# A change to a kernel

A Trainium2 kernel in raw Bass. Each change is traced through the code before it is run; then its result is given, and at the end why.

## The inputs

The reference program's inputs, by name, type and shape:

~~~text
x: float32 [8, 256, 256]
ctx_1024: float32 [8, 256, 256]
fside_Bx1xSxS2_0: float32 [8, 1, 256, 256]
L0_attn_in_proj_w: float32 [256, 1288]
L0_attn_conv_weight: float32 [768, 1, 4]
L0_attn_conv_bias: float32 [768]
L0_attn_dt_bias: float32 [8]
L0_attn_A_log: float32 [8]
L0_attn_D_param: float32 [8]
L0_attn_norm_weight: float32 [512]
L0_attn_out_proj_w: float32 [512, 256]
L0_xattn_Wq: float32 [1024, 256]
L0_xattn_Wk: float32 [1024, 256]
L0_xattn_Wv: float32 [1024, 256]
L0_xattn_Wo: float32 [256, 1024]
L0_ffn_g1: float32 [256]
L0_ffn_g2: float32 [256]
L0_ffn_wq: float32 [256, 256]
L0_ffn_wk: float32 [256, 64]
L0_ffn_wv: float32 [256, 64]
L0_ffn_wo: float32 [256, 256]
L0_ffn_gate: float32 [256, 4]
L0_ffn_w1: float32 [4, 256, 768]
L0_ffn_w2: float32 [4, 768, 256]
L0_ffn_w3: float32 [4, 256, 768]
~~~

## The kernel

This version passes the check below. Parts that the changes do not touch are left out, as marked.

~~~python
from contextlib import ExitStack
import numpy as np
import concourse.bass as bass
from concourse import mybir
F32 = mybir.dt.float32
I32 = mybir.dt.int32
FR = mybir.dt.float32r
ALU = mybir.AluOpType
ACT = mybir.ActivationFunctionType
AX_X = mybir.AxisListType.X
P = 128
B, S, D = 8, 256, 256
KD = D // P
TOK = B * S
GT = 4
NG = TOK // (P * GT)
GN = GT * P
QT = S // P
DI, NST, NH, HD, TAPS = 512, 128, 8, 64, 4
# ... lines 20 to 24 left out
XI = XH * XD
ET = XI // P
# ... lines 27 to 33 stand in the diff
HT = HID // P
NEG = -1e30
C_ID, C_UPTO, C_AFTER, C_CAUSAL, C_ROW, C_LOW = 0, 128, 256, 384, 640, 644
# ... lines 37 to 39 left out
NT = TOK // P
SLOTS = 2 * NT + NE - 1
SW = SLOTS + SLOTS % 2
def constants():
    c = np.zeros((P, C_ALL), np.float32)
    i = np.arange(P)
    c[:, C_ID:C_ID + P] = np.eye(P)
# ... lines 47 to 53 stand in the diff
    c[:, C_TOK:C_TOK + NT] = np.arange(NT)[None, :] * P + i[:, None]
    c[:, C_LEFT:C_LEFT + NT] = TOK - c[:, C_TOK:C_TOK + NT]
    return c
def rope_tables():
    inv = (1.0 / np.float32(10000.0) ** (np.arange(0, AD, 2, dtype=np.float32) / np.float32(AD))).astype(np.float32)
# ... lines 59 to 61 left out
def semaphores(nc, ctx, stage, names):
    return {n: ctx.enter_context(nc.semaphore(f"{stage}_{n}")) for n in names.split()}
# ... lines 64 to 66 left out
def split_matmul(pe, out, a, b, start, stop):
    (ah, al), (bh, bl) = a, b
    pe.matmul(out, ah, bl, start=start, stop=False)
    pe.matmul(out, al, bh, start=False, stop=False)
    return pe.matmul(out, ah, bh, start=False, stop=stop)
# ... lines 72 to 80 left out
    def link(self, ins):
        self.then(ins)
        self.sync()
# ... lines 84 to 90 left out
def root_seed(dve, ch, out, tmp):
    scaled, _, t = tmp
# ... lines 93 to 99 left out
    ch.link(dve.scalar_tensor_tensor(out=out, in0=q, scalar=-FIRST_TERM, in1=scaled, op0=ALU.add, op1=ALU.mult))
# ... lines 101 to 103 left out
    ch.link(dve.scalar_tensor_tensor(out=q, in0=q, scalar=1.0 / 0.375 ** 2, in1=t, op0=ALU.mult, op1=ALU.mult))
    ch.link(dve.scalar_tensor_tensor(out=p, in0=q, scalar=-10.0 / 3, in1=q, op0=ALU.add, op1=ALU.mult))
    ch.link(dve.scalar_tensor_tensor(out=out, in0=p, scalar=5.0, in1=out, op0=ALU.add, op1=ALU.mult))
# ... lines 107 to 126 left out
    for _ in range(n):
        pe.matmul(bank[:].rearrange("p (a b) -> p a b", b=P), K["identr"][:],
                  K["identr"][:].unsqueeze(1).to_broadcast([P, GN // P, P]), start=True, stop=True)
def part_high(act, out, psum, scale=None):
    if scale is None:
        return act.activation(out, psum, ACT.Copy)
    return act.activation(out, psum, ACT.Identity, scale=scale)
def part_low(dve, out, psum, high, scale=None):
    return dve.scalar_tensor_tensor(out=out, in0=psum, scalar=1.0 if scale is None else scale,
                                    in1=high.bitcast(F32), op0=ALU.mult, op1=ALU.subtract)
# ... lines 137 to 143 left out
def load_weights(nc, ctx, I, W, RAWS, K, XN, ps, stored):
# ... lines 145 to 147 left out
    for n in LATE:
        s[f"{n}_in"] = ctx.enter_context(nc.semaphore(f"w_{n}_in"))
    CONV, GATE = slice(DI, PROJ), slice(0, DI)
    with ExitStack() as own:
        st, mv, rstd, nt = (own.enter_context(nc.sbuf_tensor(f"w_{n}", shape, F32)) for n, shape in
# ... lines 153 to 158 left out
        def _(sp):
            sp.dma_start(XN[:], I["x"][0]).then_inc(s["x_in"], 16)
            sp.dma_start(raw[:, :, CONV], I["win"][:, :, CONV]).then_inc(s["win_conv_in"], 16)
# ... lines 162 to 168 stand in the diff
        def _(pe):
            pe.wait_ge(s["const_in"], 16)
            transposes_in(pe, xn, K["const"][:, C_ID:C_ID + P], ps, KD, s["x_normed"], s["x_turned"])
        @block.scalar
        def _(act):
            act.dma_start(K["const"][:], I["const"][:, 0:C_N]).then_inc(s["const_in"], 16)
            for n in ("rope", "taps", "tapb", "nw", "g1", "g2", "dtb", "alog", "dpar"):
                act.dma_start(K[n][:], I[n]).then_inc(s["small_in"], 16)
# ... lines 177 to 188 left out
        def _(dve):
# ... lines 190 to 206 left out
def project_values(pe, bank, n, context, W):
    t, half = n // 2, n % 2
    for k in range(KD):
        ins = split_matmul(pe, bank[:], [x[:, k, t * P:(t + 1) * P] for x in context],
                           [w[:, k, half * 512:(half + 1) * 512] for w in W["wv"]], k == 0, k == KD - 1)
# ... lines 212 to 220 left out
def project_dt(pe, bank, K, W):
    for k in range(KD):
        ins = split_matmul(pe, bank[0:NH, :], [w[:, k, PROJ - NH:PROJ] for w in W["win"]],
                           (K["uh"][:, k, :], K["ul"][:, k, :]), k == 0, k == KD - 1)
    return ins
def project_conv(pe, bank, n, K, W):
    w0 = DI + ORDER[n] * P
    for k in range(KD):
        ins = split_matmul(pe, bank[:], [w[:, k, w0:w0 + P] for w in W["win"]],
                           (K["uh"][:, k, :], K["ul"][:, k, :]), k == 0, k == KD - 1)
    return ins
def project_gate(pe, bank, t, K, W):
    for k in range(KD):
        ins = split_matmul(pe, bank[:], (K["uh"][:, k, t * P:(t + 1) * P], K["ul"][:, k, t * P:(t + 1) * P]),
                           [w[:, k, 0:DI] for w in W["win"]], k == 0, k == KD - 1)
    return ins
def stage_mamba(nc, ctx, g, I, W, RAWS, K, XN, XG, CX, ps, s, w, last):
    with ExitStack() as own:
        def sb(name, shape, dt=F32):
            return own.enter_context(nc.sbuf_tensor(f"a_{name}{g}", shape, dt))
# ... lines 241 to 262 left out
        ident = K["const"][:, C_ID:C_ID + P]
        upto, after = K["const"][:, C_UPTO:C_UPTO + P], K["const"][:, C_AFTER:C_AFTER + P]
        AHEAD = 2 if g else 0
# ... lines 266 to 462 left out
            def squares(t):
                act.wait_ge(s["y_gated"], t + 1)
                if t:
                    act.wait_ge(s["y_squares"], t)
                act.activation(sq, y[:, t % 2, :], ACT.Square, accum_out=ss[:, t:t + 1]).then_inc(s["y_squares"], 1)
# ... lines 468 to 609 left out
def stage_cross(nc, ctx, g, W, RAWS, K, XN, XG, CX, KL, ps, s, w, last):
    with ExitStack() as own:
        def sb(name, shape, dt=F32):
            return own.enter_context(nc.sbuf_tensor(f"b_{name}{g}", shape, dt))
# ... lines 614 to 624 left out
        AHEAD, PB = 3, 4
        pp = sb("pp", [P, PB, QT, S])
        nm, sums, rc = sb("nm", [P, PB, QT]), sb("sums", [P, PB, QT]), sb("rc", [P, PB, QT])
        pt = sb("pt", [P, 2, 2 * S])
        first_heads = sb("first_heads", [P, 2, ET // 2, GN], FR)
        PJ, S2, T2, O2 = (ps[0], ps[3]), ps[1:3], ps[4:6], ps[6:8]
        ident = K["const"][:, C_ID:C_ID + P]
        NU = ET * 2
        NHD = 2 * NU
        NV = GT * 2
        RB = [bank[:, i * D:(i + 1) * D] for bank in PJ for i in range(QT)]
# ... lines 636 to 682 left out
            def normalise(n):
                pool.wait_ge(s["sums_inverted"], n + 1)
                pool.tensor_tensor(pp[:, n % PB], pp[:, n % PB], rc[:, n % PB].unsqueeze(2).to_broadcast([P, QT, S]),
                                   ALU.mult).then_inc(s["probs_normalised"], 1)
# ... lines 687 to 711 left out
            def scores(n):
                u, hp = n // 2, n % 2
                j, b = u // 2, u % 2
                if b == 0 and hp == 0:
                    pe.wait_ge(MQ[j % 2], 32 * (j // 2 + 1))
                    pe.wait_ge(MK[j % 2], 64 * (j // 2 + 1))
                    pe.wait_ge(ML[j % 2], 64 * (j // 2 + 1))
                if n >= 2:
                    pe.wait_ge(s["scores_masked"], 2 * (n - 1))
                for qt in range(QT):
                    out = S2[n % 2][:, qt * S:(qt + 1) * S]
                    pe.matmul(out, qst[:, j % 2, hp, tokens(b, qt)], klst[j % 2][:, hp, b * S:(b + 1) * S],
                              start=True, stop=False)
                    ins = pe.matmul(out, qst[:, j % 2, hp, tokens(b, qt)], kst[:, j % 2, hp, b * S:(b + 1) * S],
                                    start=False, stop=True)
                ins.then_inc(s["scores_ready"], 1)
# ... lines 728 to 738 left out
            def values(u):
                j, b = u // 2, u % 2
                for hp in range(2):
                    pe.wait_ge(PT[hp], u + 1)
                if u >= 2:
                    pe.wait_ge(s["heads_low"], u - 1)
                for kt in range(QT):
                    for hp, rows in enumerate(own_rows):
                        ins = pe.matmul(O2[u % 2][rows, 0:S], va[:, b * QT + kt, 2 * j + hp, :],
                                        pt[:, hp, kt * S:(kt + 1) * S], start=kt == 0, stop=kt == QT - 1)
                ins.then_inc(s["values_ready"], 1)
# ... lines 750 to 799 left out
        def _(act):
# ... lines 801 to 806 left out
            def place(j, which):
                act.wait_ge(s["qk_projected"], projected(j, which))
                if which == 0:
                    if j >= 2:
                        act.wait_ge(s["scores_ready"], 4 * (j - 1))
                    for hp, r in enumerate(own_rows):
                        ins = act.activation(qst[r, j % 2, hp, :], bank_of(j, which)[r, :], ACT.Copy)
                    ins.then_inc(s["q_high"], 1)
                else:
                    if j:
                        act.wait_ge(MK[(j - 1) % 2], 64 * ((j - 1) // 2 + 1))
                        act.wait_ge(s["k_low"], j)
                    act.activation(kh[:], bank_of(j, which)[:], ACT.Copy).then_inc(s["k_high"], 1)
# ... lines 820 to 843 left out
            for n in range(2 * NU + 4):
                if n < NHD:
                    for qt in range(QT):
                        act.wait_ge(s["scores_masked"], 2 * n + qt + 1)
                        act.activation(pp[:, n % PB, qt, :], pp[:, n % PB, qt, :], ACT.Exp, bias=nm[:, n % PB, qt:qt + 1],
                                       scale=-1.0, accum_out=sums[:, n % PB, qt:qt + 1]).then_inc(s["probs_exp"], 1)
# ... lines 850 to 853 left out
                if n >= AHEAD and n - AHEAD < NHD and (n - AHEAD) % 2 == 0:
                    place_probs(n - AHEAD)
                if n >= 5 and n % 2 == 1:
                    high((n - 5) // 2)
# ... lines 858 to 864 stand in the diff
        def _(dve):
            ch = Chain(dve, s["chain"])
            def place_v(n):
                t, half, bank = n // 2, n % 2, ps[n % 4]
# ... lines 869 to 880 left out
            def invert(n):
                dve.wait_ge(s["probs_exp"], 2 * (n + 1))
                dve.reciprocal(rc[:, n % PB], sums[:, n % PB]).then_inc(s["sums_inverted"], 1)
            def place(n):
                dve.wait_ge(s["probs_turned"], n + 1)
                if n >= 2:
                    dve.wait_ge(s["values_ready"], n // 2)
                dve.tensor_copy(pt[:, 1, :], T2[1][:]).then_inc(s["probs_placed_by_vector"], 1)
# ... lines 889 to 930 left out
                dve.tensor_tensor(XG[:, t, :], XG[:, t, :], RB[t], ALU.add).then_inc(s["residual_added"], 1)
# ... lines 932 to 936 left out
def stage_attention(nc, ctx, g, I, W, K, XN, XG, RAW, rows_of, ps, s, weights_in, last):
    weights, at_rows, at_out = rows_of
    with ExitStack() as own:
# ... lines 940 to 949 stand in the diff
        nt, nt2, roots = sb("nt", [P, 3, GT]), sb("nt2", [P, 3, 2, GT]), sb("roots", [P, 2, GT])
        rstd, scale = roots[:, 0], roots[:, 1]
        mv = K["moments"]
        ln = sb("ln", [P, GT, D])
# ... lines 954 to 975 stand in the diff
        RB = (*SB, OB[0])
        NHD = 2 * AH
        PER = 2 * REP
        NEXT = (NHD - 10, NHD - 6)
        block = own.enter_context(nc.Block())
# ... lines 981 to 997 stand in the diff
        def _(sp):
            sp.dma_start(XN[:], I["x"][(g + 1) % NG]).then_inc(s["next_x_in"], 16)
            clear(sp, last)
# ... lines 1001 to 1007 left out
            sp.wait_ge(s["residual_added"], GT)
            sp.dma_start(at_out[g], XG[:]).then_inc(s["stored"], 16)
            sp.wait_ge(s["h_normed"], GT)
# ... lines 1011 to 1037 stand in the diff
            transposes_in(pe, xr, ident, TB, KD, s["y_normed"], s["y_turned"])
            keep_busy(pe, OB[1], K, 10)
            pe.wait_ge(s["y_low"], KD)
            for t in range(GT):
                for k in range(KD):
                    ins = split_matmul(pe, ps[t][:, 0:AQKV], (uh[:, k, t * P:(t + 1) * P], ul[:, k, t * P:(t + 1) * P]),
# ... lines 1044 to 1065 stand in the diff
                if i:
# ... lines 1067 to 1121 stand in the diff
                    for t in range(QT):
# ... lines 1123 to 1129 stand in the diff
            repeat_first(0)
            pe.wait_ge(s["v_copied"], 1)
            keep_busy(pe, BB, K, 6)
# ... lines 1133 to 1148 stand in the diff
                        pe.wait_ge(s["built_placed"], 3 * AKV - 3)
                        pe.wait_ge(s["next_normed"], GT)
                    else:
                        pe.wait_ge(s["next_low"], k)
# ... lines 1153 to 1179 stand in the diff
                project_conv(pe, RB[0], 1, K, W)
                project_gate(pe, RB[1], 0, K, W)
            else:
                keep_busy(pe, OB[1], K, 12)
            pe.wait_ge(s["h_normed"], GT)
            turn_half(1, xr, TB[0], s["h_turned"])
            if g < NG - 1:
                project_gate(pe, OB[0], 1, K, W).then_inc(s["next_projected"], 1)
                pe.wait_ge(s["next_projected"], 1)
        @block.scalar
        def _(act):
            for k in range(KD):
                act.wait_ge(s["y_turned"], k + 1)
# ... lines 1193 to 1272 stand in the diff
                act.wait_ge(s["h_turned"], hf + 1)
                for k in range(KD):
                    part_high(act, half(oh, hf)[:, k, :], turned(TB[1 - hf])[:, k, :], K["g2"][:, k:k + 1]).then_inc(s["h_high"], 1)
        @block.vector
        def _(dve):
# ... lines 1278 to 1296 left out
            for t in range(GT):
                dve.wait_ge(s["qkv_projected"], t + 1)
                src, a, b = halves(ps[t][:, 0:NR * AD]), halves(ra[:, t % 2]), halves(rb[:, t % 2])
                if t >= 2:
                    dve.wait_ge(s["qk_rotated"], t - 1)
                ch.then(dve.tensor_tensor(a, src, K["rope"][:, t % QT, 0, :].unsqueeze(1).unsqueeze(1)
                                          .to_broadcast([P, NR, 2, HALF]), ALU.mult))
# ... lines 1304 to 1337 stand in the diff
                        dve.wait_ge(s["next_x_in"], 16)
                    moments(dve, ch, XN[:, step, :], st[:, step, :], mvn[:, step, :])
                elif step == GT:
# ... lines 1341 to 1345 left out
                elif step == GT + 2:
                    root_last(dve, ch, rstn[:], tmp)
                else:
# ... lines 1349 to 1370 stand in the diff
                dve.tensor_tensor(ln[:, t, :], ln[:, t, :], RB[t][:, 0:D], ALU.add).then_inc(s["h_ready"], 1)
            def add_x(t):
                dve.wait_ge(s["h_ready"], t + 1)
                dve.tensor_tensor(XG[:, t, :], XG[:, t, :], ln[:, t, :], ALU.add).then_inc(s["residual_added"], 1)
            def norm(hf):
# ... lines 1376 to 1378 left out
                for t in range(hf * QT, (hf + 1) * QT):
                    dve.tensor_scalar(xr[:, t, :], ln[:, t, :], rs[:, t:t + 1], float(D) ** 0.5,
                                      ALU.mult, ALU.mult).then_inc(s["h_normed"], 1)
            def low(hf):
                dve.wait_ge(s["h_high"], (hf + 1) * KD)
                for k in range(KD):
                    part_low(dve, half(ol, hf)[:, k, :], turned(TB[1 - hf])[:, k, :], half(oh, hf)[:, k, :],
# ... lines 1386 to 1393 stand in the diff
            add(3)
            add_x(1)
# ... lines 1396 to 1401 left out
def stage_experts(nc, ctx, I, K, W, RAW, normed_rows, out, at_stage, ps, s, stored):
    with ExitStack() as own:
        def sb(name, shape, dt=F32):
            return own.enter_context(nc.sbuf_tensor("e_" + name, shape, dt))
# ... lines 1406 to 1433 left out
        ident = K["const"][:, C_ID:C_ID + P]
        upto, after = K["const"][:, C_UPTO:C_UPTO + P], K["const"][:, C_AFTER:C_AFTER + P]
        low_of = K["const"][:, C_LOW:C_LOW + NE * NE].rearrange("p (e j) -> p e j", e=NE)
        LG, SUMS, LIST = ps[7], ps[6], ps[5]
        UA, UB, UC, HT0, HT1, XB, DN = ps[0], ps[1], ps[2], ps[3], ps[4], ps[5], ps[6:8]
        END = HID - MID
        gathered = [s[f"gathered_{i}"] for i in range(3)]
        PIECES = [x for e in range(NE) for x in ((0, e, 0), (0, e, 1), (1, e, 0))]
# ... lines 1442 to 1728 left out
SEM_A = ("early_masked context_high context_low v_projected next_ctx next_mask x_times_dt decay_rates decay_sums decays_masked dt_projected dt_copied dt_turned "
         "conv_done conv_projected z_projected conv_silu x_turned small_bank_read chunk_scores "
         "decays_exp z_gated decay_sums_half scores_decayed y_product x_decayed state_part "
         "state_product y_gated y_low y_turned residual_added out_projected conv_begun minus_abs_dt "
         "exp_dt y_high y_squares chunk_decays_exp logits_ready logits_copied den_inverted rates_chain chain")
SEM_B = ("probs_placed_by_scalar probs_placed_by_vector q_moved_even q_moved_odd k_moved_even k_moved_odd "
         "k_low_moved_even k_low_moved_odd q_low k_high v_placed_by_scalar v_placed_by_vector v_projected k_low qk_projected "
# ... lines 1736 to 1745 stand in the diff
         "gathered_0 gathered_1 gathered_2 x_turned x_high x_low up_first up_last up_mid first_tanh last_tanh "
         "first_silu last_silu last_ready first_ready hidden_turned hidden_high hidden_low down_ready rows_scaled scattered")
def decoder_layer(nc, I, out):
    with ExitStack() as ctx:
        def sb(name, shape, dt=F32):
            return ctx.enter_context(nc.sbuf_tensor(name, shape, dt))
        ps = [ctx.enter_context(nc.psum_tensor(f"bank{i}", [P, 512], F32)) for i in range(8)]
        K = {"const": sb("const", [P, C_N]), "g2": sb("g2", [P, KD]), "logits": sb("logits", [P, NT, NE])}
# ... lines 1754 to 1760 left out
        with ExitStack() as attn:
            sA = semaphores(nc, attn, "a", SEM_A)
            sB = semaphores(nc, attn, "b", SEM_B)
            def sb(name, shape, dt=F32):
                return attn.enter_context(nc.sbuf_tensor(name, shape, dt))
            at_weights = nc.sbuf_base
            W = {"gate": gate}
            RAWS = {"gate": nc.alloc_sbuf_tensor_at("raw_gate", [P, KD, NE], F32, offset=at_gate_low)}
# ... lines 1769 to 1780 left out
            K["identr"] = sb("identr", [P, P], FR)
# ... lines 1782 to 1808 left out
    def rows(w):
        w = _np.asarray(w)
        return w.reshape(w.shape[0] // P, P, -1).transpose(1, 0, 2)
# ... lines 1812 to 1833 left out
    I = {n: nc.dram_tensor(f"in_{n}", a.shape, F32, kind="ExternalInput").ap()
                           for n, a in ((n, arrays[f"in_{n}"]) for n in laid)}
# ... lines 1836 to 1839 left out
~~~

## The check

Each version is built for the chip and then run in the instruction-level simulator with its race detector on. The run must end, and the outputs must be finite and agree with the reference within bounds. A version can fail by a data race, a semaphore race, a deadlock, NaN or inf, wrong values, a read of memory that it has not written, or a refusal by the build. The simulator fills memory that was never written with NaN and refuses most reads of bytes that still belong to an earlier tile. The race detector takes semaphore waits and drains, with what follows from them, as order. Queue order serves between TensorE's matmuls and transposes, except in the row-tile case below; on another engine it does not order a compute instruction's write after an earlier compute instruction's read, whatever the distance. It also counts as data races, when nothing orders them, two engines on one PSUM bank and 32-partition quadrant, reads included; two matmuls from different row tiles of one tiling mode into one bank and quadrant; and two Pool instructions in which different Q7 cores both read or both write the same 16 partitions, the cores being counted from each operand's start partition. A wait on an engine's compute instruction covers its earlier compute instructions. Most reads of SBUF or PSUM bytes last written under another tensor's name are refused, padding included.

## Change 1, to the kernel above

~~~diff
--- before.py
+++ after.py
@@ -27,7 +27,6 @@
 AH, AKV, AD = 16, 4, 16
 REP = AH // AKV
 AQKV = (AH + 2 * AKV) * AD
-AVW = AD + 1
 RMS_EPS = 1.1920928955078125e-07
 NE, HID = 4, 3 * D
 UP, MID = 2 * HID, 512
@@ -47,7 +46,7 @@
     c[:, C_UPTO:C_UPTO + P] = i[:, None] <= i[None, :]
     c[:, C_AFTER:C_AFTER + P] = i[:, None] > i[None, :]
     c[:, C_CAUSAL + P:C_CAUSAL + 2 * P] = np.where(i[None, :] > i[:, None], NEG, 0.0)
-    c[:, C_ROW:C_ROW + REP] = (i[:, None] % (REP * AD)) // AD == np.arange(REP)[None, :]
+    c[:, C_ROW:C_ROW + REP] = (i[:, None] % (REP * AD)) // (2 * AD) == np.arange(REP)[None, :]
     e = np.arange(NE)
     c[:, C_LOW:C_LOW + NE * NE] = (e[None, :] < e[:, None]).reshape(1, NE * NE)
     c[:, C_IOTA:C_IOTA + P] = i
@@ -162,7 +161,13 @@
             sp.dma_start(raw[:, :, GATE], I["win"][:, :, GATE]).then_inc(s["win_gate_in"], 16)
             sp.wait_ge(s["small_in"], 144)
             for n in LATE:
-                sp.dma_start(RAWS[n][:], I[n]).then_inc(s[f"{n}_in"], 16)
+                if n == "awo":
+                    for r in range(REP):
+                        for c in range(2):
+                            sp.dma_start(RAWS[n][(2 * r + c) * AD:(2 * r + c + 1) * AD],
+                                         I[n][(c * REP + r) * AD:(c * REP + r + 1) * AD]).then_inc(s["awo_in"], 16)
+                else:
+                    sp.dma_start(RAWS[n][:], I[n]).then_inc(s[f"{n}_in"], 16)
             sp.wait_ge(s["x_in"], 16)
             sp.sem_inc(stored, 32)
         @block.tensor
@@ -858,7 +863,7 @@
                 if n % 4 == 3 and n // 4 < len(SPLIT):
                     i = n // 4
                     name, k = SPLIT[i]
-                    act.wait_ge(w[f"{name}_in"], 16)
+                    act.wait_ge(w[f"{name}_in"], 32 * REP if name == "awo" else 16)
                     act.activation(piece_of(W[name][0], name, k, SIZE[name]), piece_of(RAWS[name], name, k, SIZE[name]),
                                    ACT.Copy).then_inc(w["cross_high"], 1)
         @block.vector
@@ -940,10 +945,9 @@
         def sb(name, shape, dt=F32):
             return own.enter_context(nc.sbuf_tensor(f"c_{name}{g}", shape, dt))
         if g < NG - 1:
-            qv = sb("qv", [P, 2, REP, GN], FR)
+            qv, kv = sb("qv", [P, 2, 2, GN], FR), sb("kv", [P, 2, 2, GN], FR)
         parts = sb("parts", [P, 2 * KD * GN], FR)
         xr = sb("xr", [P, GT, D])
-        qs = parts[:].rearrange("p (t g c d) -> p t g c d", t=GT, g=AKV, c=2)
         oh, ol = (x.rearrange("p (k n) -> p k n", k=KD) for x in (parts[:, 0:KD * GN], parts[:, KD * GN:2 * KD * GN]))
         K["h"] = oh, ol
         st, mvn, rstn = sb("st", [P, GT, 6]), sb("mvn", [P, GT, 2]), sb("rstn", [P, GT])
@@ -954,22 +958,22 @@
         sq, ss, rs = sb("sq", [P, D]), sb("ss", [P, GT]), sb("rs", [P, GT])
         uh, ul = K["uh"], K["ul"]
         NR, HALF = AH + AKV, AD // 2
-        ra, rb = sb("ra", [P, 2, NR * AD]), sb("rb", [P, 2, NR * AD])
         rot = sb("rot", [P, 2, NR * AD])
         ks = sb("ks", [P, GT, AKV, 2, AD], FR)
-        v = sb("v", [P, GT, AKV, AVW])
+        v = sb("v", [P, GT, AKV, 2 * AD])
         if g == NG - 1:
-            qv = sb("qv", [P, 2, REP, GN], FR)
-        kv = sb("kv", [P, 2, 2, GN], FR)
-        qb = rot[:].rearrange("p a b -> p (a b)")[:, 0:GN]
+            qv, kv = sb("qv", [P, 2, 2, GN], FR), sb("kv", [P, 2, 2, GN], FR)
+        heads = sb("heads", [P, KD, 2, GN], FR)
+        qs = heads[:].rearrange("p k b n -> p (k b n)"), parts[:]
         kT = sb("kT", [P, GN], FR)
-        repeat = sb("repeat", [P, 2 * AKV, 2 * REP, AD], FR)
-        NB = 3
-        pp = sb("pp", [P, 4, NB * P])
-        nm = sb("nm", [P, 4, QT])
-        pt = sb("pt", [P, 4, NB * P])
-        rc = sb("rc", [P, 2, 2 * QT])
-        ot = sb("ot", [P, GT, AH * AD])
+        repeat = sb("repeat", [P, 2 * AKV, 4, AD], FR)
+        repeated = repeat[:].rearrange("p (m a) b d -> p m (a b d)", a=2)
+        AHEAD, PB, VB_, NB = 3, 5, 2 * REP, 3
+        pp = sb("pp", [P, PB, NB * P])
+        nm, sums, rc = sb("nm", [P, PB, QT]), sb("sums", [P, PB, QT]), sb("rc", [P, PB, NB])
+        pt = sb("pt", [P, VB_, NB * P])
+        spare = pt[:].rearrange("p a b -> p (a b)")
+        ra, rb = (spare[:, i * 2 * NR * AD:(i + 1) * 2 * NR * AD].rearrange("p (a b) -> p a b", a=2) for i in range(2))
         ident, identr = K["const"][:, C_ID:C_ID + P], K["identr"][:]
         causal = K["const"][:, C_CAUSAL:C_CAUSAL + QT * P]
         BB, SB, TB, OB = ps[0], ps[1:4], ps[4:6], ps[6:8]
@@ -981,17 +985,30 @@
         FIRST = 2
         KB, QB, VB = TB, (OB[0], BB), (OB[1], OB[1])
         NORM = 8
-        early = pt[:, 3, 0:QT * P]
-        def first_q(hf):
-            return early if hf == 0 else qb[:, QT * P:GN]
         def cols(hf):
             return slice(hf * QT * P, (hf + 1) * QT * P)
-        def rows(r):
-            return K["const"][:, C_ROW + r:C_ROW + r + 1]
+        def rotated(x, t):
+            return rot[:, t % 2, x * AH * AD // 2:(x + 1) * AH * AD // 2].rearrange("p (a h d) -> p a h d", a=REP, h=2).unsqueeze(
+                2).to_broadcast([P, REP, 2, 2, AD])
+        def doubled(x, t):
+            at = t * 2 * REP * P
+            return qs[x][:, at // 2:at // 2 + REP * P].rearrange("p (a b h c d) -> p a b h c d", a=REP, b=2, h=2, c=2)
+        def pair(t, m, a):
+            at = (t * REP + m % 2 * 2 + a) * P
+            return qs[m // 2][:, at:at + P]
+        def rows(a):
+            return K["const"][:, C_ROW + a:C_ROW + a + 1]
         def half(t, hf):
             return t[:, :, hf * 2 * P:(hf + 1) * 2 * P]
         def turned(bank):
             return bank[:].rearrange("p (k n) -> p k n", k=KD)
+        def evacuated(i):
+            return (i + 1) // 2, slice((0, 0, S)[i], (GN, S, GN)[i])
+        def by_scalar(n):
+            return n % 3 == 0
+        def placed(n):
+            mine = [i for i in range(n + 1) if by_scalar(i) == by_scalar(n)]
+            return s["probs_placed_by_scalar" if by_scalar(n) else "probs_placed_by_vector"], len(mine)
         def where(n):
             return n // PER, n % PER // REP, n % REP
         @block.sync
@@ -1011,27 +1028,21 @@
             sp.dma_start(at_rows[g], xr[:]).then_inc(s["stored"], 16)
         @block.gpsimd
         def _(pool):
-            pool.memset(v[:, :, :, AD], 1.0).then_inc(s["ones_set"], 1)
+            pool.memset(v[:], 0.0).then_inc(s["values_cleared"], 1)
             pool.tensor_copy(repeat[:], identr.bitcast(F32).rearrange("p (a d) -> p a d", d=AD).unsqueeze(2)
-                             .to_broadcast([P, 2 * AKV, 2 * REP, AD])).then_inc(s["repeat_set"], 1)
+                             .to_broadcast([P, 2 * AKV, 4, AD])).then_inc(s["repeat_set"], 1)
             for t in range(GT):
-                pool.wait_ge(s["qk_high"], 2 * t + 2)
-                q = rot[:, t % 2, 0:AH * AD].rearrange("p (g d) -> p g d", g=AKV)
+                pool.wait_ge(s["qk_high"], 3 * t + 1)
                 k = rot[:, t % 2, AH * AD:NR * AD].rearrange("p (g d) -> p g d", g=AKV)
                 pool.tensor_tensor(ks[:, t, :, 1, :], k, ks[:, t, :, 0, :].bitcast(F32), ALU.subtract).then_inc(s["qk_low"], 1)
-                pool.tensor_tensor(qs[:, t, :, 1, :], q, qs[:, t, :, 0, :].bitcast(F32), ALU.subtract).then_inc(s["qk_low"], 1)
-            for hf in range(2):
-                pool.wait_ge(s["first_q_placed"], hf + 1)
-                for r in range(FIRST, REP):
-                    pool.tensor_scalar(qv[:, 0, r, cols(hf)], first_q(hf), rows(r), None,
-                                       ALU.mult).then_inc(s["q_masked"], 1)
-            for m in range(1, AKV):
-                pool.wait_ge(s["built_placed"], 3 * m - 2)
-                if m >= 2:
-                    pool.wait_ge(s["scores_ready"], PER * (m - 1))
-                for r in range(REP):
-                    pool.tensor_scalar(qv[:, m % 2, r, :], qb, rows(r), None,
-                                       ALU.mult).then_inc(s["q_masked"], 1)
+                for x in range(2):
+                    pool.wait_ge(s["qk_high"], 3 * t + 2 + x)
+                    pool.tensor_tensor(doubled(x, t)[:, :, :, :, 1, :], rotated(x, t), doubled(x, t)[:, :, :, :, 0, :].bitcast(F32),
+                                       ALU.subtract).then_inc(s["qk_low"], 1)
+            for n in range(NHD):
+                pool.wait_ge(s["sums_inverted"], n + 1)
+                pool.tensor_tensor(pp[:, n % PB].rearrange("p (i k) -> p i k", i=NB), pp[:, n % PB].rearrange("p (i k) -> p i k", i=NB),
+                                   rc[:, n % PB].unsqueeze(2).to_broadcast([P, NB, P]), ALU.mult).then_inc(s["probs_normalised"], 1)
         @block.tensor
         def _(pe):
             keep_busy(pe, OB[1], K, 16)
@@ -1044,22 +1055,20 @@
                                        [w[:, k, :] for w in W["aqkv"]], k == 0, k == KD - 1)
                 ins.then_inc(s["qkv_projected"], 1)
             def turn_first(hf):
-                pe.wait_ge(s["qk_low"], 2 * QT * (hf + 1))
+                pe.wait_ge(s["qk_low"], 3 * QT * (hf + 1))
                 for t in range(QT):
                     ins = pe.transpose(KB[hf][:, t * P:(t + 1) * P].bitcast(FR),
                                        ks[:, hf * QT + t].rearrange("p g c d -> p (g c d)"), identr)
                 ins.then_inc(s["k_turned"], 1)
-                for t in range(QT):
-                    ins = pe.transpose(QB[hf][:, t * P:(t + 1) * P].bitcast(FR),
-                                       qs[:, hf * QT + t, 0].rearrange("p a b -> p (a b)"), identr)
+                for a in range(2):
+                    for t in range(QT):
+                        ins = pe.transpose(QB[hf][:, (a * QT + t) * P:(a * QT + t + 1) * P].bitcast(FR), pair(hf * QT + t, 0, a), identr)
                 ins.then_inc(s["first_q_built"], 1)
             def repeat_first(hf):
                 pe.wait_ge(s["k_copied"], hf + 1)
                 if hf:
                     pe.wait_ge(s["first_kv_placed"], hf)
-                for part in range(2):
-                    ins = pe.matmul(VB[hf][:, part * QT * P:(part + 1) * QT * P],
-                                    repeat[:, part].rearrange("p a d -> p (a d)"), kT[:, cols(hf)], start=True, stop=True)
+                ins = pe.matmul(VB[hf][:, 0:QT * P], repeated[:, 0], kT[:, cols(hf)], start=True, stop=True)
                 ins.then_inc(s["first_kv_built"], 1)
             def build(i):
                 m, what = i // 3 + 1, i % 3
@@ -1067,55 +1076,48 @@
                     pe.wait_ge(s["built_placed"], i)
                 else:
                     pe.wait_ge(s["first_q_placed"], 2)
-                    pe.wait_ge(s["first_masked"], 2 * FIRST)
-                if what:
-                    pe.matmul(BB[:], repeat[:, 2 * m + what - 1].rearrange("p a d -> p (a d)"), kT[:], start=True,
-                              stop=True).then_inc(s["built_ready"], 1)
+                if what == 2:
+                    pe.matmul(BB[:], repeated[:, m], kT[:], start=True, stop=True).then_inc(s["built_ready"], 1)
                     return
                 for t in range(GT):
-                    ins = pe.transpose(BB[:, t * P:(t + 1) * P].bitcast(FR), qs[:, t, m].rearrange("p a b -> p (a b)"), identr)
+                    ins = pe.transpose(BB[:, t * P:(t + 1) * P].bitcast(FR), pair(t, m, what), identr)
                 ins.then_inc(s["built_ready"], 1)
             def scores(n):
                 m, b, r = where(n)
                 if m == 0:
-                    if r < FIRST:
-                        pe.wait_ge(s["first_masked"], FIRST * b + r + 1)
-                    else:
-                        pe.wait_ge(s["q_masked"], (REP - FIRST) * b + r + 1 - FIRST)
-                    if r == 0:
-                        pe.wait_ge(s["first_kv_placed"], b + 1)
-                else:
-                    if n % PER == 0:
-                        pe.wait_ge(s["built_placed"], 3 * m)
-                    if n % PER < REP:
-                        pe.wait_ge(s["q_masked"], REP * m + r + 1)
+                    pe.wait_ge(s["first_q_placed"], b + 1)
+                    pe.wait_ge(s["first_kv_placed"], b + 1)
+                elif n % PER == 0:
+                    pe.wait_ge(s["built_placed"], 3 * m)
                 if n < 3:
                     pe.wait_ge(s["v_copied"], n + 2)
                 else:
                     pe.wait_ge(s["scores_masked"], 2 * (n - 2))
                 for qt in range(QT):
                     at, w = (b * QT + qt) * P, (qt + 1) * P
-                    for part in range(2):
-                        ins = pe.matmul(SB[n % 3][:, qt * P:qt * P + w], qv[:, m % 2, r, at:at + P],
-                                        kv[:, m % 2, part, b * S:b * S + w], start=part == 0, stop=part == 1)
+                    ins = pe.matmul(SB[n % 3][:, qt * P:qt * P + w], qv[:, m % 2, r // 2, at:at + P],
+                                    kv[:, m % 2, r % 2, b * S:b * S + w], start=True, stop=True)
                 ins.then_inc(s["scores_ready"], 1)
             def turn(n):
-                pe.wait_ge(s["probs_exp"], 2 * (n + 1))
+                pe.wait_ge(s["probs_normalised"], n + 1)
                 if n >= 2:
-                    pe.wait_ge((s["probs_placed_by_scalar"], s["probs_placed_by_vector"])[n % 2], n // 2)
+                    pe.wait_ge(*placed(n - 2))
                 for i in range(NB):
-                    ins = pe.transpose(TB[n % 2][:, i * P:(i + 1) * P], pp[:, n % 4, i * P:(i + 1) * P], ident)
+                    ins = pe.transpose(TB[n % 2][:, i * P:(i + 1) * P], pp[:, n % PB, i * P:(i + 1) * P], ident)
                 ins.then_inc(s["probs_turned"], 1)
-            def values(n):
-                u, hp = n // 2, n % 2
-                b = where(n)[1]
-                pe.wait_ge((s["probs_placed_by_scalar"], s["probs_placed_by_vector"])[n % 2], n // 2 + 1)
-                if hp == 0 and u >= 2:
-                    pe.wait_ge(s["heads_normalised"], u - 1)
-                for qt, i, kt in ((0, 0, 0), (1, 1, 0), (1, 2, 1)):
-                    at = (hp * QT + qt) * AKV * AVW
-                    ins = pe.matmul(OB[u % 2][:, at:at + AKV * AVW], pt[:, n % 4, i * P:(i + 1) * P],
-                                    v[:, b * QT + kt].rearrange("p a b -> p (a b)"), start=kt == 0, stop=kt == qt)
+            def values(u):
+                m, b, _ = where(REP * u)
+                for r in range(REP):
+                    pe.wait_ge(*placed(REP * u + r))
+                if u == 2 * AKV - 1:
+                    pe.wait_ge(s["heads_low"], 2)
+                out = [OB[m // 2][r * 2 * AD:(r + 1) * 2 * AD, b * S:(b + 1) * S] for r in range(REP)]
+                first, last = u % 4 == 0, u % 4 == 3
+                for r in range(REP):
+                    pe.matmul(out[r], v[:, b * QT, m, :], pt[:, (REP * u + r) % VB_, 0:2 * P], start=first, stop=False)
+                for r in range(REP):
+                    ins = pe.matmul(out[r][:, P:2 * P], v[:, b * QT + 1, m, :], pt[:, (REP * u + r) % VB_, 2 * P:NB * P],
+                                    start=False, stop=last)
                 ins.then_inc(s["values_ready"], 1)
             def turn_half(hf, src, bank, done):
                 for k in range(KD):
@@ -1123,7 +1125,6 @@
                         ins = pe.transpose(bank[:, (k * QT + t) * P:(k * QT + t + 1) * P],
                                            src[:, hf * QT + t, k * P:(k + 1) * P], ident)
                 ins.then_inc(done, 1)
-            pe.wait_ge(s["ones_set"], 1)
             pe.wait_ge(s["repeat_set"], 1)
             keep_busy(pe, OB[1], K, 8)
             turn_first(0)
@@ -1133,16 +1134,17 @@
             turn_first(1)
             scores(0)
             repeat_first(1)
-            scores(1)
+            for n in range(1, AHEAD):
+                scores(n)
             for n in range(NHD + 1):
-                if n + 2 < NHD:
-                    scores(n + 2)
+                if n + AHEAD < NHD:
+                    scores(n + AHEAD)
                 if n < NHD:
                     turn(n)
                 if n % PER in (0, 2, 4) and n // PER + 1 < AKV:
                     build(3 * (n // PER) + n % PER // 2)
-                if n >= 1:
-                    values(n - 1)
+                if n >= 4 and (n - 4) % REP == 0:
+                    values((n - 4) // REP)
                 if n in NEXT:
                     k = NEXT.index(n)
                     if k == 0:
@@ -1153,27 +1155,22 @@
                     for t in range(GT):
                         ins = pe.transpose(BB[:, t * P:(t + 1) * P], xr[:, t, k * P:(k + 1) * P], ident)
                     ins.then_inc(s["next_turned"], 1)
-                if n == NHD - 2:
-                    pe.wait_ge(s["heads_normalised"], (NHD - REP) // 2)
-                    turn_half(0, ot, BB, s["heads_turned"])
             def project(t):
-                pe.wait_ge(s["heads_low"], t // QT + 1)
+                pe.wait_ge(s["heads_low"], 2 + t // QT)
                 for k in range(KD):
-                    ins = split_matmul(pe, RB[t][:, 0:D], (oh[:, k, t * P:(t + 1) * P], ol[:, k, t * P:(t + 1) * P]),
+                    ins = split_matmul(pe, RB[t][:, 0:D], [heads[:, k, part, t * P:(t + 1) * P] for part in range(2)],
                                        [w[:, k, :] for w in W["awo"]], k == 0, k == KD - 1)
                 ins.then_inc(s["out_projected"], 1)
             pe.wait_ge(s["scores_masked"], 2 * NHD)
             project(0)
             project(1)
-            pe.wait_ge(s["heads_normalised"], NHD // 2)
-            turn_half(1, ot, TB[0], s["heads_turned"])
             if g < NG - 1:
                 pe.wait_ge(s["next_low"], KD)
-                project_dt(pe, OB[1], K, W)
+                project_conv(pe, BB, 0, K, W)
             project(2)
             project(3)
             if g < NG - 1:
-                project_conv(pe, BB, 0, K, W)
+                project_dt(pe, OB[1], K, W)
             pe.wait_ge(s["h_normed"], QT)
             turn_half(0, xr, TB[1], s["h_turned"])
             if g < NG - 1:
@@ -1193,80 +1190,76 @@
                 part_high(act, uh[:, k, :], TB[k][:], K["g1"][:, k:k + 1]).then_inc(s["y_high"], 1)
             def split(t):
                 act.wait_ge(s["qk_rotated"], t + 1)
-                q = rot[:, t % 2, 0:AH * AD].rearrange("p (g d) -> p g d", g=AKV)
                 k = rot[:, t % 2, AH * AD:NR * AD].rearrange("p (g d) -> p g d", g=AKV)
                 act.activation(ks[:, t, :, 0, :], k, ACT.Copy).then_inc(s["qk_high"], 1)
-                act.activation(qs[:, t, :, 0, :], q, ACT.Copy).then_inc(s["qk_high"], 1)
+                for x in range(2):
+                    act.activation(doubled(x, t)[:, :, :, :, 0, :], rotated(x, t), ACT.Copy).then_inc(s["qk_high"], 1)
             def copy_k(hf):
                 act.wait_ge(s["k_turned"], hf + 1)
                 act.activation(kT[:, cols(hf)], KB[hf][:, 0:QT * P], ACT.Copy).then_inc(s["k_copied"], 1)
-            def mask_first(hf, r):
-                act.wait_ge(s["first_q_built"], hf + 1)
-                act.activation(qv[:, 0, r, cols(hf)], QB[hf][:, 0:QT * P], ACT.Copy, scale=rows(r)).then_inc(s["first_masked"], 1)
             def place_first_q(hf):
                 act.wait_ge(s["first_q_built"], hf + 1)
-                act.activation(first_q(hf), QB[hf][:, 0:QT * P], ACT.Copy).then_inc(s["first_q_placed"], 1)
+                act.activation(qv[:, 0, :, cols(hf)], QB[hf][:].rearrange("p (a n) -> p a n", a=2), ACT.Copy).then_inc(s["first_q_placed"], 1)
             def place_first_kv(hf):
                 act.wait_ge(s["first_kv_built"], hf + 1)
-                act.activation(kv[:, 0, :, cols(hf)], VB[hf][:].rearrange("p (c n) -> p c n", c=2),
-                               ACT.Copy).then_inc(s["first_kv_placed"], 1)
+                for a in range(2):
+                    ins = act.activation(kv[:, 0, a, cols(hf)], VB[hf][:, 0:QT * P], ACT.Copy, scale=rows(a))
+                ins.then_inc(s["first_kv_placed"], 1)
             def built(i):
                 m, what = i // 3 + 1, i % 3
                 act.wait_ge(s["built_ready"], i + 1)
-                if what == 0:
-                    act.wait_ge(s["q_masked"], 2 * (REP - FIRST) + REP * (m - 1))
-                    ins = act.activation(qb, BB[:], ACT.Copy)
+                if m >= 2:
+                    act.wait_ge(s["scores_ready"], PER * (m - 1))
+                if what == 2:
+                    for a in range(2):
+                        ins = act.activation(kv[:, m % 2, a, :], BB[:], ACT.Copy, scale=rows(a))
                 else:
-                    if m >= 2:
-                        act.wait_ge(s["scores_ready"], PER * (m - 1))
-                    ins = act.activation(kv[:, m % 2, what - 1, :], BB[:], ACT.Copy)
+                    ins = act.activation(qv[:, m % 2, what, :], BB[:], ACT.Copy)
                 ins.then_inc(s["built_placed"], 1)
+            def place(n):
+                act.wait_ge(s["probs_turned"], n + 1)
+                if n >= VB_:
+                    act.wait_ge(s["values_ready"], n // REP - 1)
+                act.activation(pt[:, n % VB_, :], TB[n % 2][:, 0:NB * P], ACT.Copy).then_inc(s["probs_placed_by_scalar"], 1)
+            def heads_high(i):
+                act.wait_ge(s["values_ready"], (4, 7, 8)[i])
+                j, at = evacuated(i)
+                part_high(act, heads[:, j, 0, at], OB[j][:, at]).then_inc(s["heads_high"], 1)
             split(0)
             split(1)
             split(2)
             copy_k(0)
-            mask_first(0, 0)
+            place_first_q(0)
             place_first_kv(0)
             split(3)
-            place_first_q(0)
-            mask_first(0, 1)
             copy_k(1)
             place_first_q(1)
             place_first_kv(1)
-            mask_first(1, 0)
-            mask_first(1, 1)
-            for n in range(NHD + 1):
+            for n in range(NHD + AHEAD + 1):
                 if n < NHD:
                     act.wait_ge(s["scores_masked"], 2 * n + 1)
-                    act.activation(pp[:, n % 4, 0:P], pp[:, n % 4, 0:P], ACT.Exp, bias=nm[:, n % 4, 0:1],
-                                   scale=-1.0).then_inc(s["probs_exp"], 1)
+                    act.activation(pp[:, n % PB, 0:P], pp[:, n % PB, 0:P], ACT.Exp, bias=nm[:, n % PB, 0:1],
+                                   scale=-1.0, accum_out=sums[:, n % PB, 0:1]).then_inc(s["probs_exp"], 1)
                     act.wait_ge(s["scores_masked"], 2 * n + 2)
-                    act.activation(pp[:, n % 4, P:NB * P], pp[:, n % 4, P:NB * P], ACT.Exp, bias=nm[:, n % 4, 1:2],
-                                   scale=-1.0).then_inc(s["probs_exp"], 1)
-                if n >= 1 and n % 2:
-                    place = n - 1
-                    act.wait_ge(s["probs_turned"], place + 1)
-                    if place >= 4:
-                        act.wait_ge(s["values_ready"], place - 3)
-                    act.activation(pt[:, place % 4, :], TB[place % 2][:, 0:NB * P], ACT.Copy).then_inc(s["probs_placed_by_scalar"], 1)
-                if n % PER in (1, 3, 5) and n // PER + 1 < AKV:
-                    built(3 * (n // PER) + n % PER // 2)
-                if n - 2 in NEXT:
-                    k = NEXT.index(n - 2)
+                    act.activation(pp[:, n % PB, P:NB * P], pp[:, n % PB, P:NB * P], ACT.Exp, bias=nm[:, n % PB, 1:2],
+                                   scale=-1.0, accum_out=sums[:, n % PB, 1:2]).then_inc(s["probs_exp"], 1)
+                if n >= AHEAD and n - AHEAD < NHD and by_scalar(n - AHEAD):
+                    place(n - AHEAD)
+                if n >= AHEAD and (n - AHEAD) % PER in (0, 2, 4) and (n - AHEAD) // PER + 1 < AKV:
+                    built(3 * ((n - AHEAD) // PER) + (n - AHEAD) % PER // 2)
+                if n - AHEAD - 1 in NEXT:
+                    k = NEXT.index(n - AHEAD - 1)
                     act.wait_ge(s["next_turned"], k + 1)
                     part_high(act, uh[:, k, :], BB[:]).then_inc(s["next_high"], 1)
-                if n == NHD - 1:
-                    act.wait_ge(s["heads_turned"], 1)
-                    part_high(act, half(oh, 0), turned(BB)).then_inc(s["heads_high"], 1)
+                if n - AHEAD - 1 in (4 * REP, 7 * REP):
+                    heads_high((n - AHEAD - 1) // (4 * REP))
+            heads_high(2)
             def squares(t):
                 act.wait_ge(s["h_ready"], t + 1)
                 if t:
                     act.wait_ge(s["h_squares"], t)
                 act.activation(sq[:], ln[:, t, :], ACT.Square, accum_out=ss[:, t:t + 1]).then_inc(s["h_squares"], 1)
-            squares(0)
-            act.wait_ge(s["heads_turned"], 2)
-            part_high(act, half(oh, 1), turned(TB[0])).then_inc(s["heads_high"], 1)
-            for t in range(1, GT):
+            for t in range(GT):
                 squares(t)
             act.wait_ge(s["out_projected"], GT)
             for hf in range(2):
@@ -1304,34 +1297,34 @@
                 ch.then(dve.tensor_tensor(b[:, :, 0], src[:, :, 1], table(t, 1), ALU.mult))
                 ch.link(dve.tensor_tensor(b[:, :, 1], src[:, :, 0], table(t, 2), ALU.mult))
                 if t >= 2:
-                    dve.wait_ge(s["qk_low"], 2 * (t - 1))
+                    dve.wait_ge(s["qk_low"], 3 * (t - 1))
                 dve.tensor_tensor(rot[:, t % 2, :], ra[:, t % 2, :], rb[:, t % 2, :], ALU.add).then_inc(s["qk_rotated"], 1)
-                dve.tensor_copy(v[:, t, :, 0:AD],
-                                ps[t][:, NR * AD:AQKV].rearrange("p (h d) -> p h d", d=AD)).then_inc(s["v_copied"], 1)
+                if t == 0:
+                    dve.wait_ge(s["values_cleared"], 1)
+                dve.tensor_copy(v[:, t].rearrange("p (a e) d -> p a (e d)", e=2).rearrange("p a (f d) -> p a f d", d=AD)[:, :, 0:4:3, :],
+                                ps[t][:, NR * AD:AQKV].rearrange("p (a e d) -> p a e d", e=2, d=AD)).then_inc(s["v_copied"], 1)
             def masked(n):
                 dve.wait_ge(s["scores_ready"], n + 1)
-                if n >= 4:
-                    dve.wait_ge(s["probs_turned"], n - 3)
+                if n >= PB:
+                    dve.wait_ge(s["probs_turned"], n - PB + 1)
                 for qt in range(QT):
                     w = slice(qt * P, qt * P + (qt + 1) * P)
-                    dve.tensor_tensor_reduce(out=pp[:, n % 4, w], in0=SB[n % 3][:, w], in1=causal[:, (QT - 1 - qt) * P:QT * P],
+                    dve.tensor_tensor_reduce(out=pp[:, n % PB, w], in0=SB[n % 3][:, w], in1=causal[:, (QT - 1 - qt) * P:QT * P],
                                              scale=-AD ** -0.5, scalar=3e38, op0=ALU.add, op1=ALU.min,
-                                             accum_out=nm[:, n % 4, qt:qt + 1]).then_inc(s["scores_masked"], 1)
+                                             accum_out=nm[:, n % PB, qt:qt + 1]).then_inc(s["scores_masked"], 1)
+            def invert(n):
+                dve.wait_ge(s["probs_exp"], 2 * (n + 1))
+                dve.reciprocal(rc[:, n % PB, 0:QT], sums[:, n % PB])
+                dve.reciprocal(rc[:, n % PB, QT:NB], sums[:, n % PB, QT - 1:QT]).then_inc(s["sums_inverted"], 1)
             def place(n):
                 dve.wait_ge(s["probs_turned"], n + 1)
-                if n >= 4:
-                    dve.wait_ge(s["values_ready"], n - 3)
-                dve.tensor_copy(pt[:, n % 4, :], TB[n % 2][:, 0:NB * P]).then_inc(s["probs_placed_by_vector"], 1)
-            def normalise(u):
-                m, b, r = where(2 * u)
-                h = m * REP + r
-                dve.wait_ge(s["values_ready"], 2 * u + 2)
-                src = OB[u % 2][:, 0:2 * QT * AKV * AVW].rearrange("p (h q d) -> p h q d", h=2, q=QT)
-                o = rc[:, u % 2].rearrange("p (h q) -> p h q", h=2)
-                ch.link(dve.reciprocal(o, src[:, :, :, m * AVW + AD]))
-                dve.tensor_tensor(ot[:, b * QT:(b + 1) * QT, h * AD:(h + 2) * AD].rearrange("p q (h d) -> p h q d", h=2),
-                                  src[:, :, :, m * AVW:m * AVW + AD],
-                                  o.unsqueeze(3).to_broadcast([P, 2, QT, AD]), ALU.mult).then_inc(s["heads_normalised"], 1)
+                if n >= VB_:
+                    dve.wait_ge(s["values_ready"], n // REP - 1)
+                dve.tensor_copy(pt[:, n % VB_, :], TB[n % 2][:, 0:NB * P]).then_inc(s["probs_placed_by_vector"], 1)
+            def heads_low(i):
+                dve.wait_ge(s["heads_high"], i + 1)
+                j, at = evacuated(i)
+                part_low(dve, heads[:, j, 1, at], OB[j][:, at], heads[:, j, 0, at]).then_inc(s["heads_low"], 1)
             def next_norm(step):
                 if step < GT:
                     if step == 0:
@@ -1349,22 +1342,22 @@
                     for t in range((step - GT - 3) * 2, (step - GT - 2) * 2):
                         dve.tensor_scalar(xr[:, t, :], XN[:, t, :], mvn[:, t, 0:1], rstn[:, t:t + 1],
                                           ALU.subtract, ALU.mult).then_inc(s["next_normed"], 1)
-            for n in range(NHD + 3):
+            for n in range(NHD + AHEAD + 1):
                 if n < NHD:
                     masked(n)
+                if 1 <= n <= NHD:
+                    invert(n - 1)
                 if NORM <= n < NORM + GT + 5:
                     next_norm(n - NORM)
-                if n - 3 in NEXT:
-                    k = NEXT.index(n - 3)
+                if n - AHEAD - 2 in NEXT:
+                    k = NEXT.index(n - AHEAD - 2)
                     dve.wait_ge(s["next_high"], k + 1)
                     part_low(dve, ul[:, k, :], BB[:], uh[:, k, :]).then_inc(s["next_low"], 1)
-                if 1 <= n <= NHD and (n - 1) % 2:
-                    place(n - 1)
-                if n >= 3 and n % 2:
-                    normalise((n - 3) // 2)
-                if n == NHD:
-                    dve.wait_ge(s["heads_high"], 1)
-                    part_low(dve, half(ol, 0), turned(BB), half(oh, 0)).then_inc(s["heads_low"], 1)
+                if n >= AHEAD and n - AHEAD < NHD and not by_scalar(n - AHEAD):
+                    place(n - AHEAD)
+                if n - AHEAD - 2 in (4 * REP, 7 * REP):
+                    heads_low((n - AHEAD - 2) // (4 * REP))
+            heads_low(2)
             def add(t):
                 dve.wait_ge(s["out_projected"], t + 1)
                 dve.wait_ge(s["layer_norm_ready"], t + 1)
@@ -1386,8 +1379,6 @@
                              K["g2"][:, k:k + 1]).then_inc(s["h_low"], 1)
             add(0)
             add(1)
-            dve.wait_ge(s["heads_high"], 2)
-            part_low(dve, half(ol, 1), turned(TB[0]), half(oh, 1)).then_inc(s["heads_low"], 1)
             norm(0)
             add(2)
             add_x(0)
@@ -1736,10 +1727,10 @@
          "scores_masked scores_ready probs_exp sums_inverted probs_normalised probs_turned values_ready heads_low "
          "x_turned x_low out_projected q_high heads_high "
          "x_high chain residual_added")
-SEM_C = ("next_projected first_q_built first_q_placed first_kv_built first_kv_placed first_masked v_copied next_x_in residual_added stored h_low ones_set repeat_set qk_high qk_low built_placed scores_ready "
-         "q_masked y_normed y_turned y_low qkv_projected built_ready scores_masked "
-         "probs_exp probs_placed_by_scalar probs_placed_by_vector probs_turned heads_normalised values_ready "
-         "k_turned k_copied next_normed next_low next_turned heads_turned heads_low out_projected h_normed "
+SEM_C = ("next_projected first_q_built first_q_placed first_kv_built first_kv_placed v_copied next_x_in residual_added stored h_low values_cleared repeat_set qk_high qk_low built_placed scores_ready "
+         "sums_inverted probs_normalised y_normed y_turned y_low qkv_projected built_ready scores_masked "
+         "probs_exp probs_placed_by_scalar probs_placed_by_vector probs_turned values_ready "
+         "k_turned k_copied next_normed next_low next_turned heads_low out_projected h_normed "
          "h_turned y_high qk_rotated next_high heads_high h_ready h_squares h_high chain layer_norm_ready")
 SEM_E = ("tables_in logits_ready logits_copied logits_shifted gate_exp chain chosen counted weights_rounded "
          "positions_ready lists_ready slots_ready weights_high weights_low_by_pool weights_low_by_vector "
~~~

### Trace

1. Hunks in order.
 - Constants: `AVW` goes; `C_ROW` masks 32-row halves of each 64.
 - Loader: `awo` arrives as 8 DMAs on `awo_in`; the cross stage waits for `32 * REP`.
 - Buffers: `qv`, `kv`, `heads`, `v`, `repeat`, `pp` (5 slots), `pt` (8 slots, `ra`/`rb` inside), `sums`, `rc`; `ot` goes.
 - Pool: clears `v`, forms low halves, normalises `pp`.
 - PE: paired-query transposes, one score matmul per query tile, `values(u)` in four 32-row slices of `OB`, new `project`.
 - ACT: `split`, `place`, `built`, `heads_high`. DVE: `v` copy, `invert`, `place`, `heads_low`.
 - Names in `SEM_C`.

2. Does the `awo` permutation match? Destination `(2 * r + c) * AD` takes source `(c * REP + r) * AD`. Output row in `heads` is r*32 + (m%2)*16 + d, and the old feature was (m%2)*64 + r*16 + d within chunk m//2. With c = m%2 these agree. The eight DMAs add 128, equal to 32*4, and only the full total is awaited.

3. Is space a risk? The old affected buffers hold 51328 bytes; the new ones are qv 8192, kv 8192, heads 8192, v 2048, repeat 2048, pp 7680, pt 12288 and 140 small, 48780 in all. For early groups `qv` plus `kv` take the 16384 bytes that `qv` had. The total shrinks.

4. Query layout. `doubled(x, t)` covers columns t*512 to t*512+511 of a 2048-column buffer, as (a 4, b 2, h 2, c 2, d 16). `rotated` gives head x*8 + 2a + h. `pair(t, m, a)` starts at (t*4 + m%2*2 + a)*128, which yields heads m*4 + 2a + h at rows b*64 + h*32 + c*16 + d.

5. Key layout. `repeated[:, m]` has column a*64 + b*16 + d selecting row (2m+a)*16+d of `kT`, which is key head m, part a. Row block a meets query copy b; c runs over query high and low. All four products are summed. `rows(a)` keeps (i%64)//32 == a, so `kv[..., r % 2, ...]` selects h = r%2 and `qv[..., r // 2, ...]` selects the pair. The scores are right.

6. Are the new operands legal? `rotated` has four written free dimensions, but h and d are contiguous (steps 16 and 1), so three suffice; the output's a, b, h steps 128, 64, 32 collapse too. The Trainium skill gives the `tensor_tensor` layout as three 3-D patterns. Whether the builder merges them is not printed; this remains a small exposure. `ACT.Copy` with `scale=rows(...)` was already used by `mask_first`.

7. Early order. `split(t)` raises `qk_high` three times; Pool waits 3t+1, 3t+2, 3t+3 and raises `qk_low` three times. `turn_first` waits 6 and 12. For t=2 the reuse of `rot` waits for 3, which covers ACT's reads through Pool's waits; t=3 waits for 6. ACT reaches `copy_k(0)` after `split(2)`, which needs only those. No cycle.

8. Who fills `v`? Pool's zeros precede DVE's `values_cleared` wait; f = 0 and 3 of (e, half) put even m in half 0 and odd m in half 1. `v_copied` carries both to PE. `ra`/`rb` share columns 0..1279 of `pt`: place(0) follows turn(0), after `turn_first(1)` waited for `qk_low` 12, so the last rotation has finished.

9. Probability slots. masked(5) waits `probs_turned` 1, so turn(0) is done, which followed `probs_normalised`, hence `rc`, `sums` and `nm` of slot 0 are free. Pool waits `sums_inverted`, raised by the second reciprocal; that covers the first. All three `rc` columns are written. place(8) waits `values_ready` 1, freeing slots 0..3; place(31) waits 6, freeing 20..23.

10. Can PE stall? At n, scores(n+3) needs masked(n), itself needing turn(n-5). turn(n) needs invert(n) at DVE trip n+1 and placed(n-2) at trip n+1; those need scores(n+1), already issued. Scores(8) at n=5 waits `built_placed` 3; built(2) is ACT trip 7 and needs scores(7), issued at n=4. Scores(16) at n=13 waits for ACT trip 15, where place(12) precedes built(5); turn(12) was issued at n=12. Scores(24) at n=21 similarly needs ACT trip 23 and scores(23). All progress.

11. `BB` in the late trips: n=22 needs `built_placed` 9, met by then; n=26 waits `next_low` 1, raised on DVE trip 27, needing only scores up to 27. Scores(29) has gone out. No cycle.

12. Do the `values` accumulations survive? u=0 starts each of four quadrants of `OB[0]`, clearing the whole bank there; u=1 writes columns 256:512 with clear bits and overwrites; u=2 and u=3 add m=1. The Trainium skill says the bits clear per bank and quadrant, so the four column slices do not disturb each other. Block 2 of `pt` adds to columns P:2P. u=4..7 repeat in `OB[1]`. Different column tiles, one row tile: no collision.

13. Does evacuation race? heads_high(0) waits 4; PE is then on `OB[1]`. heads_high(1) waits 7, and values(7) waits `heads_low` 2, so no write meets either read. ACT raises this at trip 32, DVE at 33; values(6) went out at PE n=28, and DVE's earlier place(29) and later place(31) need turns 29 and 31, which PE issues before values(7). No deadlock. Columns 0:256 are read without a `stop` of their own; the Trainium skill allows a synchronised read inside a group.

14. `heads` overlays `qs[0]`. Its last PE readers are builds for m=1 at n=0 and 2, before values(3), so `values_ready` 4 closes it. `parts` is read until n=18; `oh` is written after `out_projected`. project(0) and (1) need pieces 0 and 1; project(2) and (3) wait 3. `project_conv` into `BB` follows `next_low` 2, and `project_dt` into `OB[1]` follows the wait for 3.

15. Forecast. No fault was met. The riskiest new access is the reading of `OB[1]` between values(6) and values(7), closed by `pe.wait_ge(s["heads_low"], 2)`. The remaining doubt is the build's treatment of the broadcast operand dimensions and of left-out uses of removed names. A pass is expected.

Verdict before the run: it passes the check (chance of passing: 73 in 100).

### Result

The version deadlocked.

~~~text
DeadlockException: Deadlock detected!
simulate(): machine quiescent with 30 timeline(s) still parked — deadlock:
  core 0 I-2675: parked on SemWait { wait: SyncWait { sync_type: semaphore, id: 107, ant_name: Some("c_residual_added"), wait_mode: sem_ge_imm, wait_value: Some(4), wait_reg: None }, receive_overhead_ns: 0 }
  core 0 I-2749: parked on SemWait { wait: SyncWait { sync_type: semaphore, id: 116, ant_name: Some("c_sums_inverted"), wait_mode: sem_ge_imm, wait_value: Some(22), wait_reg: None }, receive_overhead_ns: 35 }
  core 0 I-3142: parked on SemWait { wait: SyncWait { sync_type: semaphore, id: 125, ant_name: Some("c_probs_placed_by_scalar"), wait_mode: sem_ge_imm, wait_value: Some(7), wait_reg: None }, receive_overhead_ns: 29 }
[cut]
~~~

## Trying a fix

The tensor engine's `c_probs_placed_by_scalar` at 7 is `turn(20)` waiting for `place(18)`; Pool's `c_sums_inverted` at 22 waits for `invert(21)`; the sync engine's `c_residual_added` at 4 follows. The message is cut before any scalar or vector line. `place(18)` is due on scalar trip 21. On trip 20 `n - AHEAD - 1` is 16, and the added index `// (4 * REP)` gives 16 // 16 = 1, so `heads_high(1)` runs and awaits `values_ready` 7. The tensor engine, stuck at n = 20, has issued only `values(3)`, count 4: a cycle. On vector trip 21 `heads_low` has the same slip, before `invert(21)`. For 28 the index is 1 again, so piece 0 is never evacuated. This repair maps 16 and 28 to 0 and 1 in both loops; weakening the count would leave piece 0 missing.

~~~diff
--- before.py
+++ after.py
@@ -1253,5 +1253,5 @@
                     part_high(act, uh[:, k, :], BB[:]).then_inc(s["next_high"], 1)
                 if n - AHEAD - 1 in (4 * REP, 7 * REP):
-                    heads_high((n - AHEAD - 1) // (4 * REP))
+                    heads_high((n - AHEAD - 1) // (7 * REP))
             heads_high(2)
             def squares(t):
@@ -1357,5 +1357,5 @@
                     place(n - AHEAD)
                 if n - AHEAD - 2 in (4 * REP, 7 * REP):
-                    heads_low((n - AHEAD - 2) // (4 * REP))
+                    heads_low((n - AHEAD - 2) // (7 * REP))
             heads_low(2)
             def add(t):
~~~

Division by 28 gives 0 for 16 and 1 for 28. Scalar trip 20 then awaits `values_ready` 4, raised at n = 16, and trip 32 awaits 7, raised at n = 28, before `values(7)` needs `heads_low` 2. No semaphore total or buffer changes. The remaining risk is what the deadlock hid: reads of `OB[1]` within an open accumulation, the reuse of `heads`, and the late projections. Recounting those waits shows no cycle, so a pass is likely. Chance of passing: 85 in 100.

The patched version stopped with an error in the simulator.

~~~text
RuntimeError: Attempt to read from psum tensor bank7 but that data is in the middle of an accumulation group. 
~~~

### A second try, on top of the first

The run shows that the first deadlock is gone and that another fault, hidden by it, now shows. Bank7 is `ps[7]`, which is `OB[1]`. `heads_high(1)` reads its columns 0:256 at `values_ready` 7. `values(4)` opened that bank with `start=first`, and only u = 7 passes `stop=last`, so after `values(6)` the group is still open and the simulator refuses the read, ordered though it is. The added count 7 in `(4, 7, 8)` set it off. The read must follow `values(7)`. Inside the loops that would block `place(30)` and `place(31)`, which `values(7)` awaits, so both pieces go behind the loops and the tensor engine's wait for `heads_low` 2 goes. That wait also kept `heads_high(2)` off `heads_low(1)`'s bank; the scalar engine must now wait instead.

~~~diff
--- before.py
+++ after.py
@@ -1110,6 +1110,4 @@
                 for r in range(REP):
                     pe.wait_ge(*placed(REP * u + r))
-                if u == 2 * AKV - 1:
-                    pe.wait_ge(s["heads_low"], 2)
                 out = [OB[m // 2][r * 2 * AD:(r + 1) * 2 * AD, b * S:(b + 1) * S] for r in range(REP)]
                 first, last = u % 4 == 0, u % 4 == 3
@@ -1223,5 +1221,7 @@
                 act.activation(pt[:, n % VB_, :], TB[n % 2][:, 0:NB * P], ACT.Copy).then_inc(s["probs_placed_by_scalar"], 1)
             def heads_high(i):
-                act.wait_ge(s["values_ready"], (4, 7, 8)[i])
+                act.wait_ge(s["values_ready"], (4, 8, 8)[i])
+                if i == 2:
+                    act.wait_ge(s["heads_low"], 2)
                 j, at = evacuated(i)
                 part_high(act, heads[:, j, 0, at], OB[j][:, at]).then_inc(s["heads_high"], 1)
@@ -1252,6 +1252,7 @@
                     act.wait_ge(s["next_turned"], k + 1)
                     part_high(act, uh[:, k, :], BB[:]).then_inc(s["next_high"], 1)
-                if n - AHEAD - 1 in (4 * REP, 7 * REP):
-                    heads_high((n - AHEAD - 1) // (7 * REP))
+                if n - AHEAD - 1 == 4 * REP:
+                    heads_high(0)
+            heads_high(1)
             heads_high(2)
             def squares(t):
@@ -1356,6 +1357,7 @@
                 if n >= AHEAD and n - AHEAD < NHD and not by_scalar(n - AHEAD):
                     place(n - AHEAD)
-                if n - AHEAD - 2 in (4 * REP, 7 * REP):
-                    heads_low((n - AHEAD - 2) // (7 * REP))
+                if n - AHEAD - 2 == 4 * REP:
+                    heads_low(0)
+            heads_low(1)
             heads_low(2)
             def add(t):
~~~

After `values(7)` the group is closed, as bank6's was when `heads_high(0)` read it. The order is then `heads_high(1)`, `heads_low(1)`, `heads_high(2)`, `heads_low(2)`, so the two engines never read bank7 together. All placements precede these in their loops, so `values(7)` cannot wait on them; `project(0)` still counts 2 and `project(2)` 3. What remains is a fault further on, in the projections or the hand-over to the next group. A pass is likely. Chance of passing: 85 in 100.

The patched version passed the check.

The run confirms that the index slip and the read of the open group are gone in the check; no chip ran it. The deadlock is cured. Against the group refusal the patch adds more order than the data need: it gives up evacuating the first half of `OB[1]` before `values(7)`. The second try's "The read must follow `values(7)`" says too much: what the refusal asks is that the group be closed before the read. Only piece 1 moves behind the loops; piece 2 stood there already. The new `heads_low` wait was not tested alone.

## Why change 1 failed

Two rules decide the runs. The first is the code's integer arithmetic: a guard that admits a trip does not make the quotient the right piece number. Before the change one evacuation of the turned heads stood at a named trip of each loop and the other behind it, with no index to compute.

The second is the simulator's: PSUM data in an accumulation group that no `stop` has closed may not be read, even when semaphores order the read. Before the change each value group began and ended within one `values(n)`, by `start=kt == 0, stop=kt == qt`, so no evacuation met an open one.

A chip would hang on the first fault too: the unsatisfiable waits are in the program, and the Trainium skill page on hangs names such dependencies as a cause. On the second it differs: the Trainium skill page on PSUM allows a synchronised read of a partial sum within a group, and gives the closing flag no observable effect.

The trace in hindsight. Step 13 is false. It says of `heads_high(1)` that "ACT raises this at trip 32", assuming that trip 20 issues `heads_high(0)`. The index was never evaluated at the two trips that the guard admits. Its "No deadlock" falls with that, and so does its placing of `heads_low(1)` on trip 33. Its rule that a synchronised read inside a group is allowed holds for the chip but not for the check, which refused the read of `OB[1]`.

Step 10 is false where it says "All progress": ACT stops at trip 20, so trip 23, needed by scores(24), is not reached, and PE already stops in `turn(20)`. Its claim for `turn` listed placed(n-2) without following ACT through `heads_high`. Step 11 is false where it calls DVE trip 27 "needing only scores up to 27": DVE has first to pass its `heads_low` call at trip 21, and stops there.

Step 15's "No fault was met" rests on these, and it took the wait for `heads_low` 2 to settle the riskiest read, which the group rule refused. Step 6's doubt about the operands is settled for the check only: the patched version was built and passed.

To carry over. When a software-pipelined loop computes a stage's index by division from the trip number, evaluate the index at every trip the guard admits, and confirm that each index occurs once and that its semaphore threshold is reachable by that trip. Where the stage reads PSUM and the code must pass this simulator, confirm too that the accumulation group is closed at that count; the chip needs only that the read is synchronised.
